# A change to a kernel

A Trainium2 kernel in raw Bass. Each change is traced through the code before it is run; then its result is given, and at the end why.

## The inputs

The reference program's inputs, by name, type and shape:

~~~text
L0_attn_x: float32 [2, 4096, 256]
L0_attn_time_mix_k: float32 [256]
L0_attn_time_mix_v: float32 [256]
L0_attn_time_mix_r: float32 [256]
L0_attn_W_k: float32 [256, 256]
L0_attn_W_v: float32 [256, 256]
L0_attn_W_r: float32 [256, 256]
L0_attn_W_o: float32 [256, 256]
L0_attn_time_decay: float32 [256]
L0_attn_time_first: float32 [256]
L0_ffn_w1_w: float32 [1024, 256]
L0_ffn_w1_s: float32 [1024]
L0_ffn_w2_w: float32 [1024, 256]
L0_ffn_w2_s: float32 [1024]
L0_ffn_h1_w: float32 [1024, 1024]
L0_ffn_h1_s: float32 [1024]
L0_ffn_h2_w: float32 [1024, 1024]
L0_ffn_h2_s: float32 [1024]
L0_ffn_w3_w: float32 [256, 1024]
L0_ffn_w3_s: float32 [256]
~~~

## The kernel

This version passes the check below. Parts that the changes do not touch are left out, as marked.

~~~python
import itertools
from contextlib import ExitStack
import numpy as np
from concourse import mybir
F32 = mybir.dt.float32
F32R = mybir.dt.float32r
BF16 = mybir.dt.bfloat16
U16 = mybir.dt.uint16
I32 = mybir.dt.int32
ALU = mybir.AluOpType
ACT = mybir.ActivationFunctionType
AX_X = mybir.AxisListType.X
# ... lines 13 to 19 stand in the diff
NEWTON_STEPS = 3
# ... lines 21 to 24 left out
    def __init__(self, ctx, nc, name, per, unit=1, ahead=1, like=None):
        self.sem = like.sem if like else ctx.enter_context(nc.semaphore(name))
# ... lines 27 to 29 left out
    def at(self, tile, k=None):
        k = self.per if k is None else k
        return tile * (self.per * self.unit) + (self.ahead * self.per + k) * self.unit
    def add(self, instruction):
        instruction.then_inc(self.sem, self.unit)
        return instruction
class Chain:
    def __init__(self, ctx, nc, name, per=0):
        self.sem = ctx.enter_context(nc.semaphore(name))
        self.per, self.n = per, 0
    def link(self, instruction):
        instruction.then_inc(self.sem, 1)
        self.n += 1
# ... lines 43 to 48 left out
    def __init__(self, ctx, nc, chunks, seqs, halves, seg, banks, tok, dve_chain, pool_chain, ahead, seqs_ahead, like=None):
        n_seqs, blocks = len(seqs), len(seqs) * halves
        self.seqs = slice(seqs[0], seqs[-1] + 1)
        self.pairs = seqs
        self.blocks = range(seqs[0] * halves, (seqs[-1] + 1) * halves)
        self.cols = slice(seqs[0] * seg, (seqs[-1] + 1) * seg)
        self.banks, self.tok = banks, tok
# ... lines 56 to 62 left out
        self.pe_wo = by_seq("pe_wo", n_seqs, like and like.pe_wo)
        self.pe_x2T = by_chunk("pe_x2T", chunks, like and like.pe_x2T)
        self.act_x = by_chunk("act_x", 2 + chunks, like and like.act_x)
        self.act_kvr = by_chunk("act_kvr", 3 * chunks, like and like.act_kvr)
        self.act_exp = by_chunk("act_exp", 5, like and like.act_exp)
        self.act_x2 = by_chunk("act_x2", chunks, like and like.act_x2)
        self.act_seed = by_seq("act_seed", n_seqs, like and like.act_seed)
        self.act_x1 = by_seq("act_x1", n_seqs, like and like.act_x1)
        self.act_norm1 = by_seq("act_norm1", blocks, like and like.act_norm1)
        self.act_norm2 = by_seq("act_norm2", blocks, like and like.act_norm2)
        self.dve_mix = by_chunk("dve_mix", 3 * chunks, like and like.dve_mix)
        self.dve_pre = by_chunk("dve_pre", 4, like and like.dve_pre)
        self.dve_q = by_chunk("dve_q", 1, like and like.dve_q)
        self.dve_den = by_chunk("dve_den", 1, like and like.dve_den)
# ... lines 77 to 79 left out
def build(nc, x, vectors, w_mix, w_ffn, s3, out):
    n_seq, T, D = x.shape
    DC = D // P
    H = 1024
    HC = H // P
    TILE = 512
    SEG = TILE // n_seq
    HALVES = SEG // P
    NB = TILE // P
    NT = T // SEG
    SW = DC * TILE
    W12, HH, W3 = DC * H, HC * H, HC * D
    Q = HH // 4
    HALF = Q // 2
    QC = HC // 2
    STEPS, SLOTS = 7, 7
    HALF_STEPS = 2 * 2 * STEPS
    USES = HALF_STEPS // SLOTS
# ... lines 98 to 101 left out
    with ExitStack() as ctx:
        def sb(name, shape, dt=F32):
            return ctx.enter_context(nc.sbuf_tensor(name, shape, dt))
        def overlay(name, shape, dt):
            with nc.sbuf_tensor(name, shape, dt) as t:
                return t
# ... lines 108 to 116 stand in the diff
        wm = sb("wm", [P, 4, DC, D])
        x_in = sb("x_in", [P, NB, D])
# ... lines 119 to 127 left out
        v_sb = sb("v_sb", [P, DC, TILE])
        x1_next = sb("x1_next", [P, NB, D])
# ... lines 130 to 132 left out
        stage2 = overlay("stage2", [P, 4 * Q], F32)
        blocks8 = sb("blocks8", [P, 8, QC, SEG])
        stage1 = overlay("stage1", [P, 7 * Q], F32)
        op_hi = sb("op_hi", [P, STEPS, QC, SEG], F32R)
        op_lo = sb("op_lo", [P, STEPS, QC, SEG], F32R)
# ... lines 138 to 140 left out
        s3_row = sb("s3_row", [P, D])
        ident = sb("ident", [P, P])
# ... lines 143 to 145 left out
        stats = sb("stats", [P, NB, 6])
        moments = sb("moments", [P, NB, 2])
# ... lines 148 to 160 left out
        acc0, acc1, acc2 = (ctx.enter_context(nc.psum_tensor(f"acc{i}", [P, 1024], F32)) for i in range(3))
        att = ctx.enter_context(nc.psum_tensor("att", [P, 1024], F32))
        BANK = [t[:, 512 * h:512 * (h + 1)] for t in (acc0, acc1, acc2, att) for h in range(2)]
        PAIRS = [(BANK[a], BANK[a + 1]) for a in (0, 4, 6, 2, 0, 4, 2, 4)]
        REUSE = {4: 1, 5: 2, 6: 4, 7: 6}
        KVR_BANK = [2, 3, 0, 1, 2, 3]
        X = [acc0, acc2]
        Y = [acc2, acc0]
        Z = acc1
        B11, T1, B21, B22, T2, T3, T4, B12 = range(8)
# ... lines 171 to 174 left out
        PLAIN_STEPS = 2 * 2 * 4
# ... lines 176 to 191 stand in the diff
        out_tok = mix_v[:].rearrange("p c t -> p (c t)").rearrange("p (b d) -> p b d", b=NB)
# ... lines 193 to 196 left out
        now, before = seq[:, :, :, 1:], seq[:, :, :, 0:SEG]
# ... lines 198 to 204 left out
        ld_const = ctx.enter_context(nc.semaphore("ld_const"))
# ... lines 206 to 212 stand in the diff
        setup_pool = ctx.enter_context(nc.semaphore("setup_pool"))
        setup_dve = ctx.enter_context(nc.semaphore("setup_dve"))
        setup_ident = ctx.enter_context(nc.semaphore("setup_ident"))
        spare = ctx.enter_context(nc.semaphore("spare"))
# ... lines 217 to 229 stand in the diff
                            like=FIRST[0]))
        WHOLE = Mixing(ctx, nc, DC, range(n_seq), HALVES, SEG, [BANK[b] for b in (6, 7, 6, 7)], by_block(norm[:]),
                       Chain(ctx, nc, "dve_chain", 40), Chain(ctx, nc, "pool_chain", 28), ahead=1, seqs_ahead=0, like=FIRST[0])
# ... lines 233 to 243 left out
        dve_loB11, dve_loT1, dve_loT23, dve_loB22, dve_loB21, dve_loT4 = (tally(f"dve_lo{n}", 1) for n in (
            "B11", "T1", "T23", "B22", "B21", "T4"))
        act_hiG11, act_hiG12, act_hiG22, act_hiG21 = (tally(f"act_hiG{n}", 1) for n in (11, 12, 22, 21))
        dve_loG11, dve_loG12, dve_loG22, dve_loG21 = (tally(f"dve_loG{n}", 1) for n in (11, 12, 22, 21))
        dve_fin = tally("dve_fin", 2)
        dve_seed, pool_rstd = tally("dve_seed", 2), tally("pool_rstd", 2)
        ld_ring = [tally(f"ld_ring{k}", USES, 16) for k in range(SLOTS)]
        ld_x = tally("ld_x", n_seq, 16)
        st_out = tally("st_out", n_seq, 16, ahead=0)
        sp_stored = tally("sp_stored", 1)
# ... lines 254 to 259 stand in the diff
        first_gate, first_silu, first_prod = (tally(n, HC, ahead=0) for n in ("first_gate", "first_silu", "first_prod"))
        pool_hi = tally("pool_hi", 8, ahead=0)
        first_hi, first_lo, first_rows = (tally(n, 4, ahead=0) for n in ("first_hi", "first_lo", "first_rows"))
        GATE, SILU, PROD = (first_gate, pe_b), (first_silu, act_silu), (first_prod, dve_prod)
        block = ctx.enter_context(nc.Block())
        @block.sync
        def _(sp):
# ... lines 267 to 280 left out
            def stored(i):
                sp.wait_ge(st_out.sem, st_out.at(i))
                sp.sem_inc(sp_stored.sem, 1)
            def fill(n, src):
                ld_ring[n % SLOTS].add(sp.dma_start(ring[:, n % SLOTS, :, :].rearrange("p c o -> p (c o)").bitcast(F32), src))
            def load_ring(n):
# ... lines 287 to 298 stand in the diff
                    load_ring((n + SLOTS) % HALF_STEPS)
            def refill_plain(l, steps):
                for n in steps:
                    sp.wait_ge(pe_half.sem, pe_half.at(0, 8 * l + n + 1))
                    if l == 0:
                        load_plain(1, n)
                    else:
                        sp.sem_inc(ld_ring[n].sem, (USES - 2) * 16)
                        load_ring(n)
            def to_scratch(l, step, src, stored):
                sp.dma_start(scratch[l, step].rearrange("h p f -> p h f"), src.rearrange("p (h f) -> p h f", h=2)).then_inc(stored, 16)
            def raw_block(l, k):
                a = 2 * W12 + l * HH + k * Q
                return w_ffn[:, a:a + Q]
            def load_area(l, k):
# ... lines 314 to 320 stand in the diff
                to_scratch(l, step, src, st_sum[l][k])
            for n in range(n_seq):
# ... lines 323 to 371 stand in the diff
            refill_plain(1, range(SLOTS))
# ... lines 373 to 382 left out
            for k, j in enumerate((1, 0)):
                sp.wait_ge(dve_last, 2 * k + 2)
                sp.dma_start(out_tiles[j, NT - 1], out_tok[:, HALVES * j:HALVES * (j + 1), :]).then_inc(st_last, 16)
            sp.wait_ge(st_last, 16 * n_seq)
        @block.tensor
        def _(pe):
            for t in (pe_a, pe_b, pe_half, pe_w3):
                t.start(pe)
            def cover(bank, moving):
                pe.matmul(bank, ident[:], moving, start=True, stop=True).then_inc(first_cover, 1)
            def keep_warm(n, moving, bank=BANK[3]):
                bank = bank[:, 0:moving.free_size()]
                for _ in range(n):
                    pe.matmul(bank, ident[:], moving, start=True, stop=True)
            def transposed(s, bank, b, c):
                return pe.transpose(bank[:, b * P:(b + 1) * P], s.tok[:, b, c * P:(c + 1) * P], ident[:])
# ... lines 399 to 417 left out
            def project_out(s, t):
                pe.wait_ge(s.dve_y.sem, s.dve_y.at(t))
                pe.wait_ge(s.act_seed.sem, s.act_seed.at(t))
                for b in s.blocks:
                    for c in range(DC):
                        mm = pe.matmul(s.banks[b // 2][:, (b % 2) * D:(b % 2 + 1) * D], v_sb[:, c, b * P:(b + 1) * P],
# ... lines 424 to 432 stand in the diff
                    s.pe_x2T.add(mm)
            def mlp(exact, part):
# ... lines 435 to 522 left out
                def first_last():
# ... lines 524 to 526 left out
                    accumulate(1, B11, 0, False)
# ... lines 528 to 537 stand in the diff
                    pe_w3.add(accumulate(3, B22, QC, False))
                def gate_first(n, chunks=range(HC)):
                    s = FIRST[n]
# ... lines 541 to 552 stand in the diff
                                pe.matmul(out, w[:, c, m * P:(m + 1) * P], act(x2_hi[:, c, s.cols]), start=(j == 0 and c == 0), stop=False,
                                          skip_group_check=True)
                                mm = pe.matmul(out, w[:, c, m * P:(m + 1) * P], act(x2_lo[:, c, s.cols]), start=False, stop=(c == DC - 1),
                                               skip_group_check=True)
                        GATE[n].add(mm)
                def plain(l, s, block, halves=(0, 1)):
# ... lines 559 to 561 left out
                    for h in halves:
                        n = 2 * block + h
# ... lines 564 to 570 stand in the diff
                            rest = (dve_lo01, dve_lo23)[block % 2]
                            pe.wait_ge(rest.sem, rest.at(0, h + 1))
                        else:
                            rest = {B11: dve_loB11, T1: dve_loT1, B21: dve_loB21, B22: dve_loB22}[k]
# ... lines 575 to 581 stand in the diff
                                mm = pe.matmul(out, act(w), act(op_lo[:, k, c, :]), start=False, stop=(block % 2 == 1 and c == QC - 1),
                                               skip_group_check=True)
# ... lines 584 to 587 left out
                def begin_plain(l, s, row):
                    if l == 0:
                        pe.wait_ge(PROD[s].sem, PROD[s].at(0, ((2, 8), (2, 6))[s][row]))
# ... lines 591 to 593 left out
                    else:
# ... lines 595 to 602 stand in the diff
# ... lines 603 to 608 left out
                if part == 2:
                    plain(0, 0, 2)
                    plain(0, 0, 3, [0])
# ... lines 612 to 623 stand in the diff
# ... lines 624 to 677 left out
            w_k = wm[:, 0, :, :].rearrange("p c d -> p (c d)")
            keep_warm(WARM[1], w_k)
            project(early_seq, 0)
            transpose_x(late_seq, 0)
            pe.wait_ge(early_seq.act_kvr.sem, early_seq.act_kvr.at(0))
# ... lines 683 to 695 stand in the diff
# ... lines 696 to 726 left out
        def _(act):
# ... lines 728 to 758 left out
            def copy_kvr(s, t, chunks=range(3 * DC)):
                for j in chunks:
                    which, e = divmod(j, DC)
# ... lines 762 to 768 stand in the diff
                act.wait_ge(s.act_kvr.sem, s.act_kvr.at(t))
# ... lines 770 to 782 stand in the diff
            def round_x2(s, t):
                for c in range(DC):
                    act.wait_ge(s.pe_x2T.sem, s.pe_x2T.at(t, c + 1))
                    s.act_x2.add(act.activation(x2_hi[:, c, s.cols], s.banks[2 + c][:, s.cols], ACT.Copy))
# ... lines 787 to 878 left out
            def gelu_plain(l, row, s):
                done = ((act_g11, act_g12), (act_g21, act_g22))[row][s]
                src, block = PLAIN_BANKS[l][s][row], PLAIN_OPERANDS[row][s]
                if s == 0:
                    act.wait_ge(first_rows.sem, first_rows.at(0, 2 * l + row + 1))
                else:
                    act.wait_ge(pe_half.sem, pe_half.at(0, 8 * l + 4 * row + 4))
                for c in range(QC):
                    gelu(l, block, src[:, c * SEG:(c + 1) * SEG], c, row * QC + c, done)
            checked = [0]
            def check_piece(at, src, sem, value):
                act.wait_ge(sem, value)
                k = checked[0]
                checked[0] += 1
                act.wait_ge(low_done, k)
                n = src.free_size()
# ... lines 895 to 904 stand in the diff
                check_piece(CHECK_AT[4] + 4 * l + k, (S1_, S3_, S2_, S4_)[k], sums[l], k + 1)
            early_seq, late_seq = FIRST
# ... lines 907 to 918 left out
            copy_x(late_seq, 0)
# ... lines 920 to 939 stand in the diff
# ... lines 940 to 944 left out
# ... lines 945 to 958 stand in the diff
# ... lines 959 to 965 left out
# ... lines 966 to 1001 stand in the diff
            round_x2(WHOLE, 1)
# ... lines 1003 to 1103 left out
        def _(dve):
# ... lines 1105 to 1108 left out
            def link(s, instruction):
                s.dve_chain.link(instruction)
            def settle(s, t):
                s.dve_chain.wait(dve, t)
# ... lines 1113 to 1150 left out
            def mix(s, t, which):
# ... lines 1152 to 1156 left out
                for c in range(DC):
                    s.dve_mix.add(dve.scalar_tensor_tensor(
# ... lines 1159 to 1166 stand in the diff
                for n in s.pairs:
# ... lines 1168 to 1173 left out
            def now_exponents(s, t):
                k4, p4 = by_seq(k_sb[:])[:, :, s.seqs], before[:, :, s.seqs]
                dve.wait_ge(s.pe_kvr.sem, s.pe_kvr.at(t, DC))
                for c in range(DC):
                    link(s, dve.scalar_tensor_tensor(by_seq(mix_k[:])[:, c, s.seqs], k4[:, c], first[:, c:c + 1], p4[:, c], ALU.add, ALU.subtract))
            def next_exponents(s, t):
                k4, p4 = by_seq(k_sb[:])[:, :, s.seqs], before[:, :, s.seqs]
                for c in range(DC):
                    link(s, dve.scalar_tensor_tensor(by_seq(norm_ch)[:, c, s.seqs], p4[:, c], decay[:, c:c + 1], k4[:, c], ALU.add, ALU.subtract))
            def exponents(s, t):
                now_exponents(s, t)
                next_exponents(s, t)
                settle(s, t)
            def now_clamps(s, t, k):
                e = mix_k[:, :, s.cols]
                dve.wait_ge(s.pe_kvr.sem, s.pe_kvr.at(t, 2 * DC))
                s.dve_pre.add(dve.tensor_scalar(mix_v[:, :, s.cols], e, 0.0, -CLAMP, ALU.min, ALU.max))
                dve.wait_ge(s.dve_pre.sem, s.dve_pre.at(t, k + 1))
                s.dve_pre.add(dve.tensor_scalar(e, e, 0.0, CLAMP, ALU.max, ALU.min))
            def next_clamps(s, t, k):
                g = norm_ch[:, :, s.cols]
                if s is WHOLE:
                    dve.wait_ge(dve_prod.sem, dve_prod.at(t - 1))
                s.dve_pre.add(dve.tensor_scalar(fresh[:, :, s.cols], g, 0.0, CLAMP, ALU.max, ALU.min))
                dve.wait_ge(s.dve_pre.sem, s.dve_pre.at(t, k + 1))
                s.dve_pre.add(dve.tensor_scalar(g, g, 0.0, -CLAMP, ALU.min, ALU.max))
# ... lines 1200 to 1212 stand in the diff
                link(s, dve.tensor_tensor(new, new, v_sb[:, :, s.cols], ALU.mult))
# ... lines 1214 to 1224 left out
            def denominator(s, t):
                dve.wait_ge(s.act_exp.sem, s.act_exp.at(t, 4))
                k_ = k_sb[:, :, s.cols]
                link(s, dve.scalar_tensor_tensor(k_, mix_k[:, :, s.cols], WKV_EPS, mix_v[:, :, s.cols], ALU.add, ALU.add))
# ... lines 1229 to 1237 left out
            def weigh(s, t):
                dve.wait_ge(s.pool_num.sem, s.pool_num.at(t))
# ... lines 1240 to 1245 stand in the diff
                for c in range(DC):
                    dve.wait_ge(s.act_x2.sem, s.act_x2.at(t, c + 1))
                    s.dve_x2.add(dve.tensor_tensor(x2_lo[:, c, s.cols], s.banks[2 + c][:, s.cols], x2_hi[:, c, s.cols].bitcast(F32),
                                                   ALU.subtract))
# ... lines 1250 to 1273 left out
            def lo_plain(k, done, n):
                dve.wait_ge(pool_hi.sem, pool_hi.at(0, n))
                lo(k, ALL, done)
# ... lines 1277 to 1365 left out
# ... lines 1366 to 1371 stand in the diff
            def set_flag(k):
                dve.wait_ge(flag_sum, k + 1)
                dve.tensor_reduce(low_max[:, k:k + 1], FLAG_BANK[k][0:1, 0:CHECKS[k]], AX_X, ALU.max).then_inc(flag_set, 1)
                dve.wait_ge(flag_set, 2 * k + 1)
                dve.tensor_scalar(general[:, k:k + 1], low_max[:, k:k + 1], 1.0, None, ALU.min).then_inc(flag_set, 1)
# ... lines 1377 to 1395 left out
            for which in range(3):
# ... lines 1397 to 1403 stand in the diff
            denominator(early_seq, 0)
            gated_denominator(early_seq, 0)
# ... lines 1406 to 1433 stand in the diff
            invert(late_seq, 0)
            weigh(late_seq, 0)
            set_flag(2)
# ... lines 1437 to 1444 stand in the diff
            ln1_statistics(WHOLE, 1)
# ... lines 1446 to 1462 left out
            running_max(WHOLE, 1, 0)
# ... lines 1464 to 1496 stand in the diff
                dve.wait_ge(st_sum[1][k], 16)
# ... lines 1498 to 1603 left out
        def _(pool):
            pool_rstd.start(pool)
            def settle(s, t):
                s.pool_chain.wait(pool, t)
# ... lines 1608 to 1621 left out
            def tile_newton(t, k):
# ... lines 1623 to 1629 stand in the diff
# ... lines 1630 to 1714 left out
~~~

## The check

Each version is built for the chip and then run in the instruction-level simulator with its race detector on. The run must end, and the outputs must be finite and agree with the reference within bounds. A version can fail by a data race, a semaphore race, a deadlock, NaN or inf, wrong values, a read of memory that it has not written, or a refusal by the build. The simulator fills memory that was never written with NaN and refuses most reads of bytes that still belong to an earlier tile.

## Change 1, to the kernel above

~~~diff
--- before.py
+++ after.py
@@ -13,7 +13,7 @@
 P = 128
 LN_EPS = 1e-5
 WKV_EPS = 1e-9
-WARM = (20, 1, 9, 2, 1)
+WARM = (20, 1, 8)
 CLAMP = 30.0
 LOWEST = float(np.finfo(np.float32).min)
 RSQRT_SEED = 0x5F3759DF - (1 << 22)
@@ -108,9 +108,9 @@
         def tally(name, per, unit=1, ahead=1):
             return Tally(ctx, nc, name, per, unit, ahead)
         NW = 2 * W12 + W3
-        CHECKS = (2, 4, 4, 1 + 8, 2 * 4)
-        CHECK_AT = (0, 2, 6, 10, 19)
-        DONE = (2, 6, 10, 23, 27)
+        CHECKS = (2, 2, 2, 1 + 8, 2 * 4)
+        CHECK_AT = (0, 2, 4, 6, 15)
+        DONE = (2, 4, 6, 18, 23)
         w_rnd = sb("w_rnd", [P, NW], F32R)
         w_raw = w_rnd[:].bitcast(F32)
         ring = sb("ring", [P, SLOTS, 2, 512], F32R)
@@ -176,16 +176,16 @@
         PLAIN_WEIGHTS = (A11, A12, A21, A22)
         PLAIN_OPERANDS = ((B11, T1), (B21, B22))
         PLAIN_BANKS = [((acc2, att), (acc0, acc1)), ((acc2, acc0), (acc2, acc0))]
-        GATE_BANKS = [[BANK[b] for b in order] for order in ((4, 5, 6, 7, 2, 3, 6, 7), (0, 1, 4, 5, 2, 3, 4, 5))]
+        GATE_BANKS = [[BANK[b] for b in order] for order in ((4, 5, 6, 7, 2, 3, 1, 6), (0, 1, 4, 5, 2, 3, 4, 5))]
         FIRST_BANKS = ([BANK[b] for b in (6, 7, 4, 5)], BANK[0:4])
         FLAG_BANK = [BANK[b] for b in (7, 0, 0, 4, 4)]
         PAIR_OF, ALL = (slice(0, 2), slice(2, 4)), slice(0, QC)
-        eighth = op_hi[:, T4, :, :].rearrange("p c t -> p (c t)").rearrange("p (c o) -> p c o", c=2)
-        PLAIN_SLOTS = [ring[:, k, :, :] for k in range(SLOTS)] + [eighth]
+        eighth = [t[:, T4, :, :].rearrange("p c t -> p (c t)").rearrange("p (c o) -> p c o", c=2) for t in (op_hi, op_lo)]
+        PLAIN_SLOTS = [[ring[:, k, :, :] for k in range(SLOTS)] + [eighth[l]] for l in range(2)]
         def flat(slot):
             return slot.rearrange("p c o -> p (c o)").bitcast(F32)
         scratch = nc.dram_tensor("scratch", [2, STEPS + 1, 2, P, HALF], F32, kind="Internal").ap()
-        w_plain = nc.dram_tensor("w_plain", [3, P, W12], F32, kind="Internal").ap()
+        w_plain = nc.dram_tensor("w_plain", [P, W3], F32, kind="Internal").ap()
         tmk, tmv, tmr, decay, first = (vec[:, DC * j:DC * (j + 1)] for j in range(5))
         s1, s2, sh1, sh2 = (vec[:, 5 * DC + HC * j:5 * DC + HC * (j + 1)] for j in range(4))
         norm_ch = norm[:].rearrange("p (c t) -> p c t", c=DC)
@@ -206,7 +206,7 @@
         ld_first = [ctx.enter_context(nc.semaphore(f"ld_first{n}")) for n in range(n_seq)]
         ld_w, through_w3, ld_s3 = (ctx.enter_context(nc.semaphore(n)) for n in ("ld_w", "through_w3", "ld_s3"))
         ld_raw = [[ctx.enter_context(nc.semaphore(f"ld_raw{l + 1}_{k}")) for k in range(4)] for l in range(2)]
-        ld_eighth = ctx.enter_context(nc.semaphore("ld_eighth"))
+        ld_eighth = [ctx.enter_context(nc.semaphore(f"ld_eighth{l + 1}")) for l in range(2)]
         sums = [ctx.enter_context(nc.semaphore(f"sums{l + 1}")) for l in range(2)]
         st_block = [[ctx.enter_context(nc.semaphore(f"st_block{l + 1}_{k}")) for k in range(4)] for l in range(2)]
         st_sum = [[ctx.enter_context(nc.semaphore(f"st_sum{l + 1}_{k}")) for k in range(4)] for l in range(2)]
@@ -217,13 +217,15 @@
         flag_sum = ctx.enter_context(nc.semaphore("flag_sum"))
         flag_set = ctx.enter_context(nc.semaphore("flag_set"))
         low_done = ctx.enter_context(nc.semaphore("low_done"))
-        st_w = ctx.enter_context(nc.semaphore("st_w"))
+        ld_stage = ctx.enter_context(nc.semaphore("ld_stage"))
         W1_AT, W2_AT, W3_AT = 0, W12, 2 * W12
         def part_of(t, a):
             return t[:, a:a + Q]
         A21_, A22_, A11_, A12_ = range(4)
         AREA = [part_of(stage2, 4 * HALF), part_of(stage2, 6 * HALF), part_of(stage1, 4 * HALF), part_of(stage1, 11 * HALF)]
         S3_, S1_, S2_, S4_ = AREA
+        STAGE = [part_of(stage2, 0), part_of(stage2, 2 * HALF)]
+        FIRST_BLOCKS = (A11_, A12_, A21_, A22_)
         first_chains = Chain(ctx, nc, "first_dve_chain"), Chain(ctx, nc, "first_pool_chain")
         FIRST = [Mixing(ctx, nc, DC, range(1), HALVES, SEG, FIRST_BANKS[0], by_block(norm_first), *first_chains, ahead=0, seqs_ahead=0)]
         FIRST.append(Mixing(ctx, nc, DC, range(1, 2), HALVES, SEG, FIRST_BANKS[1], by_block(norm_first), *first_chains, ahead=1, seqs_ahead=1,
@@ -254,6 +256,8 @@
         st_x1 = tally("st_x1", n_seq, 16)
         dve_last, st_last = (ctx.enter_context(nc.semaphore(n)) for n in ("dve_last", "st_last"))
         first_cover = ctx.enter_context(nc.semaphore("first_cover"))
+        first_wo = ctx.enter_context(nc.semaphore("first_wo"))
+        first_x1 = ctx.enter_context(nc.semaphore("first_x1"))
         first_moments = ctx.enter_context(nc.semaphore("first_moments"))
         first_seed = ctx.enter_context(nc.semaphore("first_seed"))
         first_rstd = ctx.enter_context(nc.semaphore("first_rstd"))
@@ -287,12 +291,17 @@
                 l, s, h = n // (2 * STEPS), n // 2 % STEPS, n % 2
                 fill(n, scratch[l, WEIGHTS[l][s], h])
             def load_plain(l, n):
-                src = scratch[l, PLAIN_WEIGHTS[n // 2], n % 2]
-                sp.wait_ge(st_block[l][n // 2], 16)
+                if l == 0:
+                    block = FIRST_BLOCKS[n // 2]
+                    src = AREA[block][:, HALF * (n % 2):HALF * (n % 2 + 1)]
+                    sp.wait_ge(ld_raw[0][block], 16)
+                else:
+                    src = scratch[1, PLAIN_WEIGHTS[n // 2], n % 2]
+                    sp.wait_ge(st_block[1][n // 2], 16)
                 if n < SLOTS:
                     fill(n, src)
                 else:
-                    sp.dma_start(flat(eighth), src).then_inc(ld_eighth, 16)
+                    sp.dma_start(flat(eighth[l]), src).then_inc(ld_eighth[l], 16)
             def refill(i, last=False):
                 for n in range(HALF_STEPS - SLOTS if last else HALF_STEPS):
                     sp.wait_ge(pe_half.sem, pe_half.at(i, n + 1))
@@ -314,7 +323,10 @@
                 sp.dma_start(AREA[k], raw_block(l, k)).then_inc(ld_raw[l][k], 16)
             def keep_blocks(l, parts):
                 for k in parts:
-                    to_scratch(l, PLAIN_WEIGHTS[k], raw_block(l, (A11_, A12_, A21_, A22_)[k]), st_block[l][k])
+                    if l == 0:
+                        sp.wait_ge(ld_raw[0][FIRST_BLOCKS[k]], 16)
+                    src = AREA[FIRST_BLOCKS[k]] if l == 0 else raw_block(1, FIRST_BLOCKS[k])
+                    to_scratch(l, PLAIN_WEIGHTS[k], src, st_block[l][k])
             def store_sum(l, k):
                 step, src = ((S1, S1_), (S3, S3_), (S2, S2_), (S4, S4_))[k]
                 sp.wait_ge(sums[l], k + 1)
@@ -323,49 +335,43 @@
                 sp.dma_start(x_in[:, HALVES * n:HALVES * (n + 1), :], x_tiles[n, 0]).then_inc(ld_first[n], 16)
             sp.dma_start(vec[:], vectors).then_inc(ld_const, 16)
             sp.dma_start(wm[:], w_mix).then_inc(ld_const, 16)
-            for n, a in enumerate((0, W12)):
-                sp.dma_start(w_plain[n], w_ffn[:, a:a + W12]).then_inc(st_w, 16)
-            keep_blocks(0, [0])
-            sp.wait_ge(st_w, 16 * 2)
+            for n in range(2):
+                sp.dma_start(STAGE[n], w_ffn[:, n * W12:(n + 1) * W12]).then_inc(ld_stage, 16)
+            load_area(0, A11_)
+            load_area(0, A12_)
+            sp.wait_ge(ld_stage, 16 * 2)
             for n, a in enumerate((W1_AT, W2_AT)):
-                sp.dma_start(w_raw[:, a:a + W12], w_plain[n]).then_inc(ld_w, 16)
-            keep_blocks(0, [1])
+                sp.dma_start(w_raw[:, a:a + W12], STAGE[n]).then_inc(ld_w, 16)
             load_plain(0, 0)
             load_plain(0, 1)
-            keep_blocks(0, [2])
-            load_plain(0, 2)
-            load_plain(0, 3)
-            keep_blocks(0, [3])
-            for n in range(4, 8):
-                load_plain(0, n)
             load_area(0, A21_)
             load_area(0, A22_)
-            sp.dma_start(w_plain[2], w_ffn[:, 2 * W12 + 2 * HH:]).then_inc(through_w3, 16)
+            for n in range(2, 8):
+                load_plain(0, n)
+            sp.dma_start(w_plain, w_ffn[:, 2 * W12 + 2 * HH:]).then_inc(through_w3, 16)
+            keep_blocks(0, (3, 0, 1))
+            sp.wait_ge(through_w3, 16)
+            sp.dma_start(w_raw[:, W3_AT:W3_AT + W3], w_plain).then_inc(through_w3, 16)
+            sp.dma_start(s3_row[:], s3.broadcast_to([P, D])).then_inc(ld_s3, 16)
             for n in range(n_seq):
                 sp.wait_ge(ld_first[n], 16)
             sp.sem_inc(ld_x.sem, 2 * 16 * n_seq)
             load_x(1)
-            load_area(0, A11_)
-            sp.wait_ge(through_w3, 16)
-            sp.dma_start(w_raw[:, W3_AT:W3_AT + W3], w_plain[2]).then_inc(through_w3, 16)
-            load_area(0, A12_)
-            sp.dma_start(s3_row[:], s3.broadcast_to([P, D])).then_inc(ld_s3, 16)
             keep_blocks(1, range(4))
             store_sum(0, 0)
             keep_x1(0)
             store_sum(0, 1)
+            load_plain(1, SLOTS)
+            refill_plain(0, range(2))
             store_sum(0, 2)
-            refill_plain(0, range(2))
+            refill_plain(0, range(2, 4))
             store_sum(0, 3)
-            refill_plain(0, range(2, 6))
-            sp.wait_ge(low_done, 15)
+            refill_plain(0, range(4, SLOTS))
+            sp.wait_ge(low_done, DONE[3] + 1)
             for k in range(4):
                 sp.wait_ge(st_sum[0][k], 16)
-            load_area(1, A21_)
-            load_area(1, A22_)
-            refill_plain(0, range(6, 8))
-            load_area(1, A11_)
-            load_area(1, A12_)
+            for k in (A21_, A22_, A11_, A12_):
+                load_area(1, k)
             for k in range(4):
                 store_sum(1, k)
             load_x(2)
@@ -424,9 +430,19 @@
                                        wm[:, 3, c, :], start=False, stop=(c == DC - 1), skip_group_check=True)
                     if b % 2:
                         s.pe_wo.add(mm)
+                    elif s is not WHOLE:
+                        mm.then_inc(first_wo, 1)
             def transpose_x2(s, t):
+                pe.wait_ge(s.act_x1.sem, s.act_x1.at(t))
+                if s is not WHOLE:
+                    for k, b in enumerate(s.blocks):
+                        pe.wait_ge(s.act_norm2.sem, s.act_norm2.at(t, k + 1))
+                        for c in range(DC):
+                            mm = transposed(s, s.banks[2 + c], b, c)
+                            if k:
+                                s.pe_x2T.add(mm)
+                    return
                 pe.wait_ge(s.act_norm2.sem, s.act_norm2.at(t))
-                pe.wait_ge(s.act_x1.sem, s.act_x1.at(t))
                 for c in range(DC):
                     for b in s.blocks:
                         mm = transposed(s, s.banks[2 + c], b, c)
@@ -528,10 +544,10 @@
                     pe.wait_ge(dve_loG21.sem, dve_loG21.at(0))
                     accumulate(0, B21, QC, False)
                     pe_w3.add(accumulate(1, B21, QC, False))
+                    transpose_x2(WHOLE, 1)
                     pe.wait_ge(dve_loG12.sem, dve_loG12.at(0))
                     accumulate(2, T1, 0, True)
                     accumulate(3, T1, 0, False)
-                    transpose_x2(WHOLE, 1)
                     sum_flags(4)
                     pe.wait_ge(dve_loG22.sem, dve_loG22.at(0))
                     accumulate(2, B22, QC, False)
@@ -541,12 +557,16 @@
                     pe.wait_ge(s.dve_x2.sem, s.dve_x2.at(0))
                     for m in chunks:
                         bank = GATE_BANKS[n][m]
+                        if n == 0 and m == 0:
+                            pe.wait_ge(ld_w, 16 * 2)
                         if n == 0 and m == 4:
                             pe.wait_ge(FIRST[1].act_kvr.sem, FIRST[1].act_kvr.at(0))
                         if n == 1 and m == 2:
                             pe.wait_ge(act_g11.sem, act_g11.at(0, QC))
-                        if m >= 6:
-                            pe.wait_ge(PROD[n].sem, PROD[n].at(0, m - 3))
+                        if n == 0 and m == 7:
+                            pe.wait_ge(PROD[0].sem, PROD[0].at(0, 3))
+                        if n == 1 and m >= 6:
+                            pe.wait_ge(PROD[1].sem, PROD[1].at(0, m - 3))
                         for j, w in enumerate((w1, w2)):
                             out = bank[:, j * SEG:(j + 1) * SEG]
                             for c in range(DC):
@@ -564,7 +584,7 @@
                         if n < SLOTS:
                             pe.wait_ge(ld_ring[n].sem, ld_ring[n].at(0, l + 1))
                         else:
-                            pe.wait_ge(ld_eighth, 16 * (l + 1))
+                            pe.wait_ge(ld_eighth[l], 16)
                         if l == 0 and s == 0:
                             pe.wait_ge(first_lo.sem, first_lo.at(0, 2 * (block % 2) + h + 1))
                         elif l == 0:
@@ -575,7 +595,7 @@
                             pe.wait_ge(rest.sem, rest.at(0))
                         for c in (2 * h, 2 * h + 1):
                             for m in range(QC):
-                                w = PLAIN_SLOTS[n][:, c % 2, m * P:(m + 1) * P]
+                                w = PLAIN_SLOTS[l][n][:, c % 2, m * P:(m + 1) * P]
                                 out = bank[:, m * SEG:(m + 1) * SEG]
                                 pe.matmul(out, act(w), act(op_hi[:, k, c, :]), start=(block % 2 == 0 and c == 0 and m % 2 == 0), stop=False,
                                           skip_group_check=True)
@@ -595,8 +615,9 @@
                         used = (act_g11, act_g21)[row]
                         pe.wait_ge(used.sem, used.at(0, 2 * QC))
                 if part == 0:
-                    gate_first(0, range(6))
-                    cover(FIRST[1].banks[1], w_k)
+                    gate_first(0, range(2))
+                    project(FIRST[1], 0, [5])
+                    gate_first(0, range(2, 6))
                     sum_flags(1)
                     gate_first(0, range(6, HC))
                     return
@@ -612,12 +633,12 @@
                     transpose_x2(FIRST[1], 0)
                     plain(0, 0, 3, [1])
                     gate_first(1)
+                    plain(0, 1, 0, [0])
                     pe.wait_ge(act_g21.sem, act_g21.at(0, QC))
                     transpose_x(WHOLE, 1)
-                    plain(0, 1, 0)
-                    plain(0, 1, 1, [0])
+                    plain(0, 1, 0, [1])
+                    plain(0, 1, 1)
                     project(WHOLE, 1, [0, 1])
-                    plain(0, 1, 1, [1])
                     plain(0, 1, 2)
                     plain(0, 1, 3)
                     project(WHOLE, 1, [2, 3, 4])
@@ -683,13 +704,13 @@
             cover(early_seq.banks[0], w_k)
             keep_warm(WARM[2], w_k)
             project_out(early_seq, 0)
-            project(late_seq, 0)
+            project(late_seq, 0, range(2 * DC))
             pe.wait_ge(setup_dve, 1)
             pe.wait_ge(low_done, DONE[0])
             pe.matmul(FLAG_BANK[0][0:1, 0:CHECKS[0]], ones[:], low_sums[:, 0:CHECKS[0]], start=True, stop=True).then_inc(flag_sum, 1)
             transpose_x2(early_seq, 0)
+            project(late_seq, 0, [2 * DC])
             pe.wait_ge(flag_set, 2)
-            keep_warm(WARM[4], w_k, BANK[7])
             general_w = pe.value_load(general[0:1, 0:1], min_val=0, max_val=1)
             with pe.If(general_w == 0):
                 mlp(True, 0)
@@ -762,7 +783,7 @@
                     act.wait_ge(s.pe_kvr.sem, s.pe_kvr.at(t, j + 1))
                     s.act_kvr.add(act.activation((k_sb, v_sb, r_sb)[which][:, e, s.cols], s.banks[KVR_BANK[j]][:, s.cols], ACT.Copy))
             def exp(s, t, k):
-                act.wait_ge(s.dve_pre.sem, s.dve_pre.at(t, ((3, 4, 1, 2) if s is WHOLE else (1, 2, 3, 4))[k]))
+                act.wait_ge(s.dve_pre.sem, s.dve_pre.at(t, (1, 2, 3, 4)[k] if isinstance(t, int) and t < 2 else (3, 4, 1, 2)[k]))
                 ap, sign = ((fresh, -1.0), (norm_ch, 1.0), (mix_v, 1.0), (mix_k, -1.0))[k]
                 s.act_exp.add(act.activation(ap[:, :, s.cols], ap[:, :, s.cols], ACT.Exp, scale=sign))
             def exp_r(s, t):
@@ -770,13 +791,22 @@
                 s.act_exp.add(act.activation(r_sb[:, :, s.cols], r_sb[:, :, s.cols], ACT.Exp, scale=-1.0))
             def seed_x(s, t):
                 act.wait_ge(s.act_kvr.sem, s.act_kvr.at(t))
-                if s is not WHOLE:
-                    act.wait_ge(first_cover, 1 + FIRST.index(s))
+                if s is FIRST[0]:
+                    act.wait_ge(first_cover, 1)
+                if s is FIRST[1]:
+                    act.wait_ge(PROD[0].sem, PROD[0].at(0, 7))
                 for j in s.pairs:
                     s.act_seed.add(act.activation(s.banks[j][:].rearrange("p (b d) -> p b d", b=2), x_in[:, 2 * j:2 * j + 2, :], ACT.Copy))
             def copy_x1(s, t):
                 if s is WHOLE:
                     act.wait_ge(st_x1.sem, st_x1.at(t - 1))
+                if s is not WHOLE:
+                    j = s.pairs[0]
+                    act.wait_ge(first_wo, 1 + j)
+                    act.activation(x1_next[:, 2 * j, :], s.banks[j][:, 0:D], ACT.Copy).then_inc(first_x1, 1)
+                    act.wait_ge(s.pe_wo.sem, s.pe_wo.at(t))
+                    s.act_x1.add(act.activation(x1_next[:, 2 * j + 1, :], s.banks[j][:, D:2 * D], ACT.Copy))
+                    return
                 for k, j in enumerate(s.pairs):
                     act.wait_ge(s.pe_wo.sem, s.pe_wo.at(t, k + 1))
                     s.act_x1.add(act.activation(x1_next[:, 2 * j:2 * j + 2, :], s.banks[j][:].rearrange("p (b d) -> p b d", b=2), ACT.Copy))
@@ -895,10 +925,12 @@
                 act.activation(unused[:, 0:n], src.bitcast(U16).rearrange("p (n two) -> p n two", two=2)[:, :, 0], ACT.Copy,
                                accum_out=low_sums[:, at:at + 1]).then_inc(low_done, 1)
             def check_gate(k):
-                check_piece(CHECK_AT[0] + k, w_raw[:, k * W12:(k + 1) * W12], ld_w, 16 * 2)
-            def check_half(l, n):
-                sem, value = (ld_ring[n].sem, ld_ring[n].at(0, l + 1)) if n < SLOTS else (ld_eighth, 16 * (l + 1))
-                check_piece((CHECK_AT[1], CHECK_AT[3])[l] + n, flat(PLAIN_SLOTS[n]), sem, value)
+                check_piece(CHECK_AT[0] + k, STAGE[k], ld_stage, 16 * 2)
+            def check_block(k):
+                check_piece(CHECK_AT[1] + k, AREA[FIRST_BLOCKS[k]], ld_raw[0][FIRST_BLOCKS[k]], 16)
+            def check_half(n):
+                sem, value = (ld_ring[n].sem, ld_ring[n].at(0, 2)) if n < SLOTS else (ld_eighth[1], 16)
+                check_piece(CHECK_AT[3] + n, flat(PLAIN_SLOTS[1][n]), sem, value)
             def check_w3():
                 check_piece(CHECK_AT[3] + 8, w_raw[:, W3_AT:W3_AT + W3], through_w3, 16 * 2)
             def check_sum(l, k):
@@ -920,20 +952,23 @@
             seed_x(early_seq, 0)
             check_gate(0)
             check_gate(1)
+            assert checked[0] == DONE[0]
+            check_block(0)
             copy_x1(early_seq, 0)
-            check_half(0, 0)
+            check_block(1)
+            assert checked[0] == DONE[1]
             copy_kvr(late_seq, 0, [0, 1])
-            check_half(0, 1)
-            copy_kvr(late_seq, 0, [2, 3])
+            copy_kvr(late_seq, 0, [2])
             ln2(early_seq, 0)
+            copy_kvr(late_seq, 0, [3])
+            round_x2(early_seq, 0)
+            check_block(2)
             copy_kvr(late_seq, 0, [4, 5])
-            round_x2(early_seq, 0)
-            check_half(0, 2)
-            check_half(0, 3)
-            assert checked[0] == DONE[1]
-            for k in range(4):
-                exp(late_seq, 0, k)
+            exp(late_seq, 0, 0)
+            exp(late_seq, 0, 1)
             exp_r(late_seq, 0)
+            exp(late_seq, 0, 2)
+            exp(late_seq, 0, 3)
             for m in range(4):
                 silu_first(0, m)
             hi_first(0, 0, 0)
@@ -945,14 +980,14 @@
             hi_first(0, 1, 0)
             hi_first(0, 1, 1)
             seed_x(late_seq, 0)
-            for n in range(4, 8):
-                check_half(0, n)
+            check_block(3)
             assert checked[0] == DONE[2]
             gelu_plain(0, 0, 0)
             copy_x1(late_seq, 0)
             check_w3()
             ln2(late_seq, 0)
             round_x2(late_seq, 0)
+            check_sum(0, 0)
             gelu_plain(0, 1, 0)
             for m in range(4):
                 silu_first(1, m)
@@ -966,36 +1001,36 @@
             hi_first(1, 1, 0)
             hi_first(1, 1, 1)
             copy_x(WHOLE, 1)
-            check_sum(0, 0)
             check_sum(0, 1)
+            check_half(7)
+            check_half(0)
+            gelu_plain(0, 0, 1)
+            copy_kvr(WHOLE, 1, [0, 1])
+            check_half(1)
+            check_half(2)
+            check_half(3)
             check_sum(0, 2)
-            copy_kvr(WHOLE, 1, [0, 1])
-            check_sum(0, 3)
-            assert checked[0] == 15
-            gelu_plain(0, 0, 1)
-            for n in range(4):
-                check_half(1, n)
+            check_half(4)
+            check_half(5)
+            copy_kvr(WHOLE, 1, [2])
+            check_half(6)
+            assert checked[0] == DONE[3]
+            copy_kvr(WHOLE, 1, [3])
             gelu_plain(0, 1, 1)
-            check_half(1, 4)
-            copy_kvr(WHOLE, 1, [2])
-            check_half(1, 5)
-            copy_kvr(WHOLE, 1, [3])
-            check_half(1, 6)
-            check_half(1, 7)
-            assert checked[0] == DONE[3]
-            copy_kvr(WHOLE, 1, [4, 5])
             for k in range(4):
                 exp(WHOLE, 1, k)
+            copy_kvr(WHOLE, 1, [4, 5])
             exp_r(WHOLE, 1)
             seed_x(WHOLE, 1)
+            check_sum(0, 3)
+            gelu_plain(1, 0, 0)
+            gelu_plain(1, 1, 0)
             check_sum(1, 0)
-            gelu_plain(1, 0, 0)
             check_sum(1, 1)
-            gelu_plain(1, 1, 0)
+            gelu_plain(1, 0, 1)
             check_sum(1, 2)
             check_sum(1, 3)
             assert checked[0] == DONE[4]
-            gelu_plain(1, 0, 1)
             copy_x1(WHOLE, 1)
             ln2(WHOLE, 1)
             gelu_plain(1, 1, 1)
@@ -1159,8 +1194,11 @@
                         by_seq(dst[:])[:, c, s.seqs], by_seq(norm_ch)[:, c, s.seqs], tm[:, c:c + 1], before[:, c, s.seqs],
                         ALU.mult, ALU.add))
             def running_max(s, t, c):
+                if s is not WHOLE:
+                    dve.wait_ge(s.act_kvr.sem, s.act_kvr.at(t, c + 1))
                 if c == 0:
-                    dve.wait_ge(s.act_kvr.sem, s.act_kvr.at(t, DC))
+                    if s is WHOLE:
+                        dve.wait_ge(s.act_kvr.sem, s.act_kvr.at(t, DC))
                     dve.wait_ge(s.dve_mix.sem, s.dve_mix.at(t))
                     link(s, dve.tensor_copy(seq[:, :, s.seqs, 0:1], carry_p[:, :, s.seqs]))
                     settle(s, t)
@@ -1200,13 +1238,13 @@
             def clamps(s, t):
                 now_clamps(s, t, 0)
                 next_clamps(s, t, 2)
-            def first_exponents(s):
-                next_exponents(s, 0)
-                settle(s, 0)
-                next_clamps(s, 0, 0)
-                now_exponents(s, 0)
-                settle(s, 0)
-                now_clamps(s, 0, 2)
+            def first_exponents(s, t):
+                next_exponents(s, t)
+                settle(s, t)
+                next_clamps(s, t, 0)
+                now_exponents(s, t)
+                settle(s, t)
+                now_clamps(s, t, 2)
             def gain(s, t):
                 dve.wait_ge(s.act_exp.sem, s.act_exp.at(t, 2))
                 new = fresh[:, :, s.cols]
@@ -1240,6 +1278,16 @@
                 settle(s, t)
                 s.dve_y.add(dve.tensor_tensor(v_sb[:, :, s.cols], fresh[:, :, s.cols], k_sb[:, :, s.cols], ALU.mult))
             def ln2_statistics(s, t):
+                if s is not WHOLE:
+                    dve.wait_ge(first_x1, 1 + FIRST.index(s))
+                    settle(s, t)
+                    link(s, dve.bn_stats(stats[:, s.blocks[0], :], x1_next[:, s.blocks[0], :]))
+                    dve.wait_ge(s.act_x1.sem, s.act_x1.at(t))
+                    link(s, dve.bn_stats(stats[:, s.blocks[1], :], x1_next[:, s.blocks[1], :]))
+                    settle(s, t)
+                    for b in s.blocks:
+                        link(s, dve.bn_aggr(moments[:, b, :], stats[:, b, :]))
+                    return
                 dve.wait_ge(s.act_x1.sem, s.act_x1.at(t))
                 statistics(s, t, x1_next)
             def rest_x2(s, t):
@@ -1366,6 +1414,15 @@
             def block_sum(l, k):
                 for block in ((A21_, A22_), (A11_,), (), (A12_,))[k]:
                     dve.wait_ge(ld_raw[l][block], 16)
+                if l == 0:
+                    over, kept = ((A22_, 3), (A21_, None), (A11_, 0), (A12_, 1))[k]
+                    if kept is not None:
+                        dve.wait_ge(st_block[0][kept], 16)
+                    for n in (2 * FIRST_BLOCKS.index(over), 2 * FIRST_BLOCKS.index(over) + 1):
+                        if n < SLOTS:
+                            dve.wait_ge(ld_ring[n].sem, ld_ring[n].at(0, 1))
+                        else:
+                            dve.wait_ge(ld_eighth[0], 16)
                 a21, a22, a11, a12 = AREA
                 dst, a, b, op = ((S1_, a21, a22, ALU.add), (S3_, a11, a21, ALU.subtract), (S2_, S1_, a11, ALU.subtract), (S4_, a12, S2_, ALU.subtract))[k]
                 combine(l, k, dst, a, b, op)
@@ -1397,7 +1454,7 @@
                 mix(early_seq, 0, which)
             for c in range(DC):
                 running_max(early_seq, 0, c)
-            first_exponents(early_seq)
+            first_exponents(early_seq, 0)
             gain(early_seq, 0)
             for c in range(DC):
                 recurrence(early_seq, 0, c)
@@ -1406,28 +1463,30 @@
             invert(early_seq, 0)
             weigh(early_seq, 0)
             mix_difference(late_seq, 0)
-            for which in range(3):
-                mix(late_seq, 0, which)
+            mix(late_seq, 0, 0)
+            mix(late_seq, 0, 1)
             ln2_statistics(early_seq, 0)
             reciprocal_deviation(early_seq, 0, early_seq.blocks)
-            for c in range(DC):
-                running_max(late_seq, 0, c)
             set_flag(0)
+            mix(late_seq, 0, 2)
+            running_max(late_seq, 0, 0)
             rest_x2(early_seq, 0)
-            first_exponents(late_seq)
+            running_max(late_seq, 0, 1)
+            first_exponents(late_seq, 0)
             gain(late_seq, 0)
             for c in range(DC):
                 recurrence(late_seq, 0, c)
+            set_flag(1)
+            denominator(late_seq, 0)
+            dve.wait_ge(ld_w, 16 * 2)
             for m in range(4):
                 prod_first(0, m)
             lo_first(0, 0, 0)
             prod_first(0, 4)
-            set_flag(1)
             prod_first(0, 5)
             lo_first(0, 0, 1)
             prod_first(0, 6)
             prod_first(0, 7)
-            denominator(late_seq, 0)
             gated_denominator(late_seq, 0)
             lo_first(0, 1, 0)
             lo_first(0, 1, 1)
@@ -1437,8 +1496,8 @@
             block_sum(0, 0)
             ln2_statistics(late_seq, 0)
             reciprocal_deviation(late_seq, 0, late_seq.blocks)
+            dve.wait_ge(ld_s3, 16)
             block_sum(0, 1)
-            dve.wait_ge(ld_s3, 16)
             rest_x2(late_seq, 0)
             dve.sem_inc(WHOLE.dve_chain.sem, WHOLE.dve_chain.per)
             dve.wait_ge(ld_x.sem, ld_x.at(1))
@@ -1464,33 +1523,32 @@
             running_max(WHOLE, 1, 1)
             lo_plain(B11, dve_loB11, 1)
             lo_plain(B21, dve_loB21, 2)
-            exponents(WHOLE, 1)
-            clamps(WHOLE, 1)
-            block_sum(1, 0)
+            first_exponents(WHOLE, 1)
             set_flag(3)
-            block_sum(1, 1)
             lo_plain(T1, dve_loT1, 3)
-            lo_plain(B22, dve_loB22, 4)
-            block_sum(1, 2)
-            block_sum(1, 3)
             gain(WHOLE, 1)
             recurrence(WHOLE, 1, 0)
             recurrence(WHOLE, 1, 1)
             denominator(WHOLE, 1)
+            lo_plain(B22, dve_loB22, 4)
             gated_denominator(WHOLE, 1)
             invert(WHOLE, 1)
+            block_sum(1, 0)
             weigh(WHOLE, 1)
+            block_sum(1, 1)
             lo_plain(B11, dve_loG11, 5)
-            lo_plain(B21, dve_loG21, 6)
+            block_sum(1, 2)
+            block_sum(1, 3)
             ln2_statistics(WHOLE, 1)
             seed(WHOLE, 1, WHOLE.blocks, dve_seed.add)
             dve.wait_ge(dve_seed.sem, dve_seed.at(0, 2))
             newton_steps(FIRST[0], WHOLE.blocks)
+            lo_plain(B21, dve_loG21, 6)
             lo_plain(T1, dve_loG12, 7)
+            lo_plain(B22, dve_loG22, 8)
             finish(0, 1, 0)
+            rest_x2(WHOLE, 1)
             set_flag(4)
-            lo_plain(B22, dve_loG22, 8)
-            rest_x2(WHOLE, 1)
             finish(0, 2, 1)
             WHOLE.dve_chain.end_tile()
             for k in range(4):
@@ -1623,7 +1681,8 @@
                 pool.wait_ge(dve_seed.sem, dve_seed.at(t - 1, k))
                 newton_steps(WHOLE, t, WHOLE.blocks, pool_rstd.add)
             def numerator(s, t):
-                pool.wait_ge(s.dve_den.sem, s.dve_den.at(t))
+                if s is not FIRST[1]:
+                    pool.wait_ge(s.dve_den.sem, s.dve_den.at(t))
                 pool.wait_ge(s.act_exp.sem, s.act_exp.at(t, 4))
                 pool.wait_ge(s.dve_q.sem, s.dve_q.at(t))
                 v_, old_q = v_sb[:, :, s.cols], by_seq(norm_ch)[:, :, s.seqs]
~~~

### Trace

1. Hunks in order.
 - WARM is cut to three entries.
 - CHECKS, CHECK_AT, DONE are renumbered.
 - GATE_BANKS[0] ends in banks 1, 6; `eighth` becomes a list over op_hi and op_lo; w_plain shrinks to [P, W3].
 - `ld_eighth` becomes two semaphores; st_w becomes ld_stage.
 - STAGE and FIRST_BLOCKS are added on stage2/stage1; first_wo and first_x1 are added.
 - load_plain and keep_blocks read AREA for l == 0.
 - The SP load order and refills are rewritten.
 - PE: project_out increments first_wo, transpose_x2 goes per block, gate_first gets new waits, the project order changes, and one cover and one keep_warm go.
 - ACT: exp indices, seed_x, copy_x1 and the checks change; `exp_r(late_seq, 0)` moves between exp 1 and exp 2; the tile-1 order changes.
 - DVE: running_max waits per chunk, first_exponents takes t, ln2_statistics is split, block_sum gains waits, and the order changes (late denominator and set_flag(1) before the prods).
 - Pool: numerator drops dve_den for FIRST[1].

2. Sizes of the staging views. With D = 256, DC = 2 and H = 1024: W12 = 2048, HH = 8192, Q = 2048, HALF = 1024. `STAGE = [part_of(stage2, 0), part_of(stage2, 2 * HALF)]` covers 0..2048 and 2048..4096. A21_ is 4096..6144 and A22_ is 6144..8192, and stage2 holds 4*Q = 8192. Each STAGE entry is W12 wide, so the copies fit and nothing overlaps there.

3. Does `eighth` meet the areas of stage1? op_hi has 7*4*256 = 7168 elements, and stage1 covers op_hi then op_lo, 14336 in all. A11_ is 4096..6144; T4 (index 6) of op_hi is 6144..7168. A12_ is 11264..13312; T4 of op_lo is 13312..14336. They are disjoint.

4. Check counts. Gates 0,1 give DONE[0] = 2; blocks 0,1 give 4; blocks 2,3 give 6. Then w3, sum(0,0), sum(0,1), seven ring halves plus the eighth (8), and sum(0,2) make 6+1+2+8+1 = 18 = DONE[3]. Then sum(0,3) and four sums of l = 1 make 23 = DONE[4]. The SP wait `low_done, DONE[3] + 1` is 19, met by sum(0,3). The columns are 6..13 halves, 14 w3, 15..22 sums: consistent.

5. SP loads for l = 0. `sp.wait_ge(ld_raw[0][block], 16)` precedes each fill from AREA. block_sum(0, 0) writes S1_ over A22_: it waits for st_block[0][3] and the fills of n = 6 and 7 (ld_ring[6], ld_eighth[0]). k = 1 overwrites A21_ after ring 4, 5; k = 2 overwrites A11_ after st_block 0 and ring 0, 1; k = 3 overwrites A12_ after st_block 1 and ring 2, 3. The overwrites are ordered after the DMA reads. A check_block read on ACT is ordered through flag counts; check_block(2) and (3) precede DONE[2], and set_flag(2) stands before block_sum(0, 0) on DVE, so these close too.

6. Late k/v/r on PE and DVE: is there a cycle? PE runs project(late) for j = 0..3, then the flag matmul, transpose_x2(early), then j = 4. DVE does set_flag(0) (needs the flag matmul), then mix(late, 2), which j = 4 needs. running_max(late, 0) waits for kvr copy 1, issued on ACT after check_block(1); its j = 0 is already projected. No wait points back.
 - j = 5 stands after gate m = 0, 1, which need ld_w and dve_x2 (rest_x2 on DVE after running_max 0). rest_x2 needs round_x2, issued on ACT after copy_kvr 2 and 3, both already projected. No cycle.

7. Gate banks. m = 4 waits for all late act_kvr, so m = 4, 5, 6 (banks 2, 3, 1) follow the kvr copies. m = 7 uses bank 6, used by m = 2, and waits for PROD[0] at 3, which is products 0..2. seed_x(late) waits for PROD[0] at 7, so the bank 1 product (m = 6) is past. These close.

8. The late exponentials. ACT now issues:
 - `exp(late_seq, 0, 0)`, `exp(late_seq, 0, 1)`, `exp_r(late_seq, 0)`, `exp(late_seq, 0, 2)`, `exp(late_seq, 0, 3)`.
 Each of them increments the same tally: exp by `s.act_exp.add(...)`, and exp_r by `s.act_exp.add(act.activation(r_sb[:, :, s.cols], ...))`. The tally has per = 5 and shares its semaphore with FIRST[0]; for late, ahead = 1, so at(0, k) = 5 + k.
 - After early the value is 5. exp 0 (fresh) makes 6, exp 1 (norm_ch) 7, exp_r 8, exp 2 (mix_v) 9, exp 3 (mix_k) 10.
 - gain waits for at(0, 2) = 7: fresh and norm_ch are ready, correct.

9. Does `denominator` still wait for both its inputs? It has `dve.wait_ge(s.act_exp.sem, s.act_exp.at(t, 4))`, that is 9 for late, then reads `mix_k[:, :, s.cols]` and `mix_v[:, :, s.cols]`. In the old order exp 3 was the fourth increment. Now 9 is reached when exp 2 ends, while exp 3 still reads and writes `mix_k` in place (`ap[:, :, s.cols]` is both output and input). The wait leaves out the very write it needs.

10. Can another edge order exp 3 before that read? Before denominator DVE executes gain (7), the recurrences, and `set_flag(1)`, which waits for flag_sum 2. That matmul comes from `sum_flags(1)` after gate m = 0..5; the flag data ends at DONE[1] = 4 checks, both before exp 0 on ACT. The gate waits printed for m = 0..5 are ld_w, dve_x2 and late act_kvr, whose last copies stand on ACT before exp 0. None is signalled after exp 3. `dve.wait_ge(ld_w, ...)` comes after denominator and is a DMA count. The left-out body of sum_flags is not visible, but no value from exp 3 or later is required by any printed line.
 - ACT being strict FIFO orders exp 2 and exp 3 with each other, not exp 3 with VectorE. The Trainium skill's architecture page says engines run in parallel and are synchronised only by semaphores, with unsynced access to one memory a hazard. So a write by ACT and a read by DVE of the same SBUF bytes are unordered.

11. Pool's numerator for FIRST[1]: it drops dve_den and keeps `act_exp.at(t, 4)` = 9 and dve_q. Its operands beyond v_ and old_q are left out, so whether it too meets exp 3's mix_k, or writes what denominator reads, is not settled here. It can only add to the finding.

12. Tile 1 for contrast: `exp(WHOLE, 1, k)` runs for k = 0..3 and exp_r comes after as the fifth, so WHOLE's at(1, 4) does cover mix_k. The exp index tuple (1, 2, 3, 4) for t < 2 matches first_exponents(WHOLE, 1), which clamps fresh, norm_ch, mix_v, mix_k in that order.

13. copy_x1 and ln2_statistics: first_wo counts 1 for the early first block and 2 for the late one; `first_wo, 1 + j` has j = 0 and 1. first_x1 is waited at 1 and 2. Reading one half of the PSUM bank while PE writes the other half would collide, as the Trainium skill's PSUM page warns: `copy_x1` reads `banks[j][:, 0:D]` after first_wo while project_out may be writing `banks[j][:, D:2*D]`, the same 2 KiB bank. PE goes on with b = 1 into the same bank, with no wait on that copy. This is an unordered same-bank access by two engines, also of the data-race kind, and it occurs earlier, in the early sequence.

14. Weighing. Two unordered pairs were found: the early PSUM bank shared by PE and ACT (step 13), and the late mix_k read at count 9 (steps 9 and 10). The second touches the very bytes exp 3 writes, and no printed edge orders it. Both belong to one class. No deadlock or refusal was found ahead of them. The forecast is a data race.

Verdict before the run: it fails with a data race (chance of passing: 4 in 100).

### Result

The version failed with a data race.

~~~text
PsumBankConflict: PSUM bank conflict (core 0): Activation READ(att) and the earlier PE WRITE(att) both use PSUM bank 6, partitions 0-31, and nothing orders them: the earlier instruction is PE instruction #54 and engine Activation is only synchronized with PE instructions through #52.
Prior Instruction I-528 :  PE Matmult out=[dt.float32@att_set+256:[[1024, 128], [1, 256]]] in=[dt.float32@wm_set+1792:[[2048, 128], [1, 256]], dt.float32@v_sb_set+640:[[1024, 128], [1, 128]]] start_tensor_calc=False stop_tensor_calc=True tile_size=(128, 128) tile_position=(0, 0)  update:S[pe_wo]++1
Current Instruction I-13016 : ACT Activation wait:S[first_wo]>=1 out=[dt.float32@x1_next_set:[[1024, 128], [1, 256]]] in=[dt.float32@att_set:[[1024, 128], [1, 256]], 0, 1, 0] func=ActivationFunctionType.Copy  update:S[first_x1]++1
~~~

## Trying a fix

Step 13 found it: ACT waits `first_wo`>=1, reads bank 6 of `att`; PE #54 writes `att`+256, and ACT is synchronised only through #52. Waiting for `pe_wo` orders both sequences. Step 9's `mix_k` slip and likely step 11's dropped `dve_den` are mended too.

~~~diff
--- before.py
+++ after.py
@@ -431,6 +431,4 @@
                     if b % 2:
                         s.pe_wo.add(mm)
-                    elif s is not WHOLE:
-                        mm.then_inc(first_wo, 1)
             def transpose_x2(s, t):
                 pe.wait_ge(s.act_x1.sem, s.act_x1.at(t))
@@ -803,5 +801,5 @@
                 if s is not WHOLE:
                     j = s.pairs[0]
-                    act.wait_ge(first_wo, 1 + j)
+                    act.wait_ge(s.pe_wo.sem, s.pe_wo.at(t))
                     act.activation(x1_next[:, 2 * j, :], s.banks[j][:, 0:D], ACT.Copy).then_inc(first_x1, 1)
                     act.wait_ge(s.pe_wo.sem, s.pe_wo.at(t))
@@ -967,7 +965,7 @@
             exp(late_seq, 0, 0)
             exp(late_seq, 0, 1)
-            exp_r(late_seq, 0)
             exp(late_seq, 0, 2)
             exp(late_seq, 0, 3)
+            exp_r(late_seq, 0)
             for m in range(4):
                 silu_first(0, m)
@@ -1682,6 +1680,5 @@
                 newton_steps(WHOLE, t, WHOLE.blocks, pool_rstd.add)
             def numerator(s, t):
-                if s is not FIRST[1]:
-                    pool.wait_ge(s.dve_den.sem, s.dve_den.at(t))
+                pool.wait_ge(s.dve_den.sem, s.dve_den.at(t))
                 pool.wait_ge(s.act_exp.sem, s.act_exp.at(t, 4))
                 pool.wait_ge(s.dve_q.sem, s.dve_q.at(t))
~~~

Both halves of `copy_x1` now follow the last projection into their bank, and the split statistics stay. With `exp_r` fifth, count 9 includes `mix_k` again, and Pool again follows `dve_den`. PE waits for neither copy before `pe_wo`, so no cycle is seen. The main risk is a hidden second fault in the large reordering of staging loads, flag checks and tile 1, where many lines are left out. Chance of passing: 58 in 100.

The patched version passed the check.

The pass confirms the bank repair; the patched version was not run on a chip. The patch cures the fault, but gives up overlapping block 0's copy with block 1's projection, and the early place of `exp_r`. No run tested the restored `dve_den` wait alone; it guesses at left-out Pool operands and may add needless order. By the printed lines, waiting for count 10 in `denominator` would order its read of `mix_k` after exp 3 and keep `exp_r` early. No run tried this, and Pool's `numerator` also waits only for count 9, with operands that are left out.

## Why change 1 failed

The rule is per bank and quadrant, not per column: the Trainium skill's PSUM page says that two engines on one bank and quadrant collide even at disjoint columns. Before the change, `copy_x1` waited for `pe_wo` and read the whole bank after its last matmul.

A run on the chip would be harmed where the accesses overlap: that page says such an overlap raises PSUM_COLLISION, and colliding readers mostly get wrong data.

The trace in hindsight. The forecast was right. Step 13 decided it, and said that the bank pair comes earlier than the `mix_k` pair.

The numbers recount: 18 checks up to DONE[3], low_done 19, act_exp 9 reached by exp 2, in stage1 A12_ ending at 13312 and T4 of op_lo at 14336.

The `mix_k` race of steps 8 to 10 was not run to: the checker stopped at the bank first. From the printed lines it is likely real, and the patched version does not have it, since its exp order puts all four before `exp_r`. Step 10 rested on the left-out `sum_flags` body, step 11 on left-out Pool operands. The pass settles neither, because the patched version also restores the order that each asked about.

To carry over. When a copy out of PSUM is split so that it starts after the first part of a matmul group, check whether the remaining matmuls still write the same bank and quadrant, since disjoint columns do not separate the two engines. When an instruction moves within a counted sequence, recheck which write each later count covers.
